# A change to a kernel

A Trainium2 kernel in Tile for eight cores. Each change is traced through the code before it is run; then its result is given, and at the end why.

## The reference

~~~python
import numpy as np
import jax
import jax.numpy as jnp
def _softmax(x, axis=-1):
    return jax.nn.softmax(x, axis=axis)
def _gelu(x):
    return jax.nn.gelu(x, approximate=True)
def _silu(x):
    return jax.nn.silu(x)
def _sigmoid(x):
    return jax.nn.sigmoid(x)
def _layernorm(x, axis=-1, eps=1e-05):
    m = jnp.mean(x, axis=axis, keepdims=True)
    v = jnp.var(x, axis=axis, keepdims=True)
    return (x - m) / jnp.sqrt(v + eps)
def _scatter_add(tgt, idx, src, axis=0):
    return tgt.at[idx].add(src)
def _segment_sum(src, seg, n):
    return jax.ops.segment_sum(src, seg, n)
kernel_name = 'mk_xattn_ffn_d1_seqx_r4_f427bd'
def setup_float32(seed: int=0):
    np.random.seed(seed)
    _w = jnp.asarray
    def _rec_inputs():
        import jax
        import jax.numpy as jnp
        _rk = jax.random.key(0)
        x = -0.0002928 + 1 * jax.random.normal(jax.random.fold_in(_rk, 1), (16, 128, 256), jnp.float32)
        _lenS = 128 - jax.random.randint(jax.random.fold_in(_rk, 7), (16,), 0, max(1, 128 // 4) + 1, jnp.int32)
        _lenS2 = 128 - jax.random.randint(jax.random.fold_in(_rk, 8), (16,), 0, max(1, 128 // 4) + 1, jnp.int32)
        _ctx_1024P = jax.random.normal(jax.random.fold_in(_rk, 11), (16, 16, 256), jnp.float32)
        _ctx_1024c = jax.random.dirichlet(jax.random.fold_in(_rk, 511), 0.3 * jnp.ones((16,), jnp.float32), (16, 128))
        _ctx_1024t = jnp.einsum('bsk,bkd->bsd', _ctx_1024c, _ctx_1024P)
        _ctx_1024t = _ctx_1024t * jax.lax.rsqrt(jnp.mean(jnp.square(_ctx_1024t)) + 1e-12) * 0.953939
        ctx_1024 = -1.39393e-06 + 0.999914 * (_ctx_1024t + 0.3 * jax.random.normal(jax.random.fold_in(_rk, 611), (16, 128, 256), jnp.float32))
        return (x, ctx_1024)
    x, ctx_1024 = _rec_inputs()
    def _L0_xattn_setup():
        import jax, jax.numpy as jnp
        import numpy as np
        EMBED = 256
        HEADS = 16
        HIDDEN = 256
        HEAD_DIM = EMBED // HEADS
        key = jax.random.key(0)
        ks = jax.random.split(key, 9)
        s = 1.0 / np.sqrt(HIDDEN)
        return {'q': jax.random.normal(ks[0], (2, 512, HIDDEN), jnp.float32), 'k': jax.random.normal(ks[1], (2, 512, HIDDEN), jnp.float32), 'v': jax.random.normal(ks[2], (2, 512, HIDDEN), jnp.float32), 'wq': jax.random.normal(ks[3], (HIDDEN, EMBED), jnp.float32) * s, 'bq': jax.random.normal(ks[4], (EMBED,), jnp.float32) * s, 'wk': jax.random.normal(ks[5], (HIDDEN, EMBED), jnp.float32) * s, 'bk': jax.random.normal(ks[6], (EMBED,), jnp.float32) * s, 'wv': jax.random.normal(ks[7], (HIDDEN, EMBED), jnp.float32) * s, 'bv': jax.random.normal(ks[8], (EMBED,), jnp.float32) * s}
    _L0_xattn_all = _L0_xattn_setup()
    _L0_xattn_in = {k: v for k, v in _L0_xattn_all.items() if k in ('wq', 'bq', 'wk', 'bk', 'wv', 'bv')}
    del _L0_xattn_all
    def _L0_ffn_setup():
        import jax, jax.numpy as jnp
        import numpy as np
        N_EMBED = 256
        FFN_HIDDEN = 1024
        NUM_EXPERTS = 8
        TOP_K = 2
        key = jax.random.key(0)
        ks = jax.random.split(key, 8)
        d, f, E = (N_EMBED, FFN_HIDDEN, NUM_EXPERTS)
        s_d = 1.0 / np.sqrt(d)
        s_f = 1.0 / np.sqrt(f)
        return {'x': jax.random.normal(ks[0], (2, 512, d), dtype=jnp.float32), 'Wg': jax.random.uniform(ks[1], (d, E), jnp.float32, -s_d, s_d), 'bg': jax.random.uniform(ks[2], (E,), jnp.float32, -s_d, s_d), 'W1': jax.random.uniform(ks[3], (E, d, f), jnp.float32, -s_d, s_d), 'b1': jax.random.uniform(ks[4], (E, f), jnp.float32, -s_d, s_d), 'W2': jax.random.uniform(ks[5], (E, f, d), jnp.float32, -s_f, s_f), 'b2': jax.random.uniform(ks[6], (E, d), jnp.float32, -s_f, s_f)}
    _L0_ffn_all = _L0_ffn_setup()
    _L0_ffn_in = {k: v for k, v in _L0_ffn_all.items() if k in ('Wg', 'bg', 'W1', 'b1', 'W2', 'b2')}
    del _L0_ffn_all
    return {'x': x, 'ctx_1024': ctx_1024, 'L0_xattn_wq': _L0_xattn_in['wq'], 'L0_xattn_bq': _L0_xattn_in['bq'], 'L0_xattn_wk': _L0_xattn_in['wk'], 'L0_xattn_bk': _L0_xattn_in['bk'], 'L0_xattn_wv': _L0_xattn_in['wv'], 'L0_xattn_bv': _L0_xattn_in['bv'], 'L0_ffn_Wg': _L0_ffn_in['Wg'], 'L0_ffn_bg': _L0_ffn_in['bg'], 'L0_ffn_W1': _L0_ffn_in['W1'], 'L0_ffn_b1': _L0_ffn_in['b1'], 'L0_ffn_W2': _L0_ffn_in['W2'], 'L0_ffn_b2': _L0_ffn_in['b2']}
def reference_float32(x, ctx_1024, L0_xattn_wq, L0_xattn_bq, L0_xattn_wk, L0_xattn_bk, L0_xattn_wv, L0_xattn_bv, L0_ffn_Wg, L0_ffn_bg, L0_ffn_W1, L0_ffn_b1, L0_ffn_W2, L0_ffn_b2):
    import jax
    import jax.numpy as jnp
    def _L0_xattn_ref(q, k, v, wq, bq, wk, bk, wv, bv):
        import jax, jax.numpy as jnp
        import numpy as np
        EMBED = 256
        HEADS = 16
        HIDDEN = 256
        HEAD_DIM = EMBED // HEADS
        B = q.shape[0]
        def split_heads(x):
            return x.reshape(B, -1, HEADS, HEAD_DIM).transpose(0, 2, 1, 3)
        qh = split_heads(q @ wq + bq)
        kh = split_heads(k @ wk + bk)
        vh = split_heads(v @ wv + bv)
        scale = 1.0 / np.sqrt(HEAD_DIM).astype(np.float32)
        scores = jnp.einsum('bhqd,bhkd->bhqk', qh, kh) * scale
        probs = jax.nn.softmax(scores, axis=-1)
        out = jnp.einsum('bhqk,bhkd->bhqd', probs, vh)
        return out.transpose(0, 2, 1, 3).reshape(B, -1, EMBED)
    def _L0_ffn_ref(x, Wg, bg, W1, b1, W2, b2):
        import jax, jax.numpy as jnp
        import numpy as np
        N_EMBED = 256
        FFN_HIDDEN = 1024
        NUM_EXPERTS = 8
        TOP_K = 2
        gate_scores = jax.nn.softmax(x @ Wg + bg, axis=-1)
        topk_scores, topk_idx = jax.lax.top_k(gate_scores, TOP_K)
        topk_scores = topk_scores / (jnp.sum(topk_scores, axis=-1, keepdims=True) + 1e-08)
        onehot = jax.nn.one_hot(topk_idx, NUM_EXPERTS, dtype=x.dtype)
        combine_w = jnp.einsum('bsk,bske->bse', topk_scores, onehot)
        output = jnp.zeros_like(x)
        for e in range(NUM_EXPERTS):
            h = jax.nn.gelu(x @ W1[e] + b1[e])
            y = h @ W2[e] + b2[e]
            output = output + y * combine_w[..., e:e + 1]
        return output
    x = x + _L0_xattn_ref(_layernorm(x, axis=-1), ctx_1024, ctx_1024, L0_xattn_wq, L0_xattn_bq, L0_xattn_wk, L0_xattn_bk, L0_xattn_wv, L0_xattn_bv)
    x = x + _L0_ffn_ref(_layernorm(x, axis=-1), L0_ffn_Wg, L0_ffn_bg, L0_ffn_W1, L0_ffn_b1, L0_ffn_W2, L0_ffn_b2)
    return x
_drawn_inputs = setup_float32
def setup_float32(seed=0):
    import zlib
    import numpy as np
    out = dict(_drawn_inputs(seed))
    spreads = {}
    factors = {'L0_xattn_bq': 3.251, 'L0_xattn_bk': 8.0, 'L0_ffn_b1': 6.962, 'L0_ffn_b2': 4.934}
    for name, (base, spread) in spreads.items():
        noise = np.random.default_rng([zlib.crc32(name.encode()), seed]).standard_normal(out[name].shape)
        drawn = base * np.exp(spread * noise) if base else spread * noise
        out[name] = jnp.asarray(drawn.astype(out[name].dtype))
    for name, factor in factors.items():
        out[name] = (out[name] * factor).astype(out[name].dtype)
    return out
def setup_inputs():
    return {k: jnp.asarray(v).astype(jnp.bfloat16) for k, v in setup_float32(0).items()}
def reference(**inputs):
    out = reference_float32(**{k: v.astype(jnp.float32) for k, v in inputs.items()})
    return jax.tree.map(lambda v: v.astype(jnp.bfloat16), out)
~~~

## The kernel

This version passes the check below. Parts that the changes do not touch are left out, as marked.

~~~python
import contextlib
import concourse.bass as bass
import concourse.tile as tile
from concourse import dve_ops
from concourse import mybir
from concourse.libnrt import (
    PhysicalAddress,
    get_dma_mask_from_physical,
    logical_to_physical_core_id,
)
F32 = mybir.dt.float32
BF16 = mybir.dt.bfloat16
I32 = mybir.dt.int32
U32 = mybir.dt.uint32
ALU = mybir.AluOpType
ACT = mybir.ActivationFunctionType
AX = mybir.AxisListType
ENG = mybir.EngineType
NE = 8
WIN = 256
def input_shard_spec():
    cores = ("core_a", "core_b", "hbm")
    return {"x": (cores, None, None), "ctx_1024": (cores, None, None)}
def kernel(tc, ins, outs):
    nc = tc.nc
    out = outs[0]
    x_d, ctx_d = ins["x"], ins["ctx_1024"]
    nosync = mybir.DependencyInfo(
        mybir.DependencyClass.NoSync, mybir.DependencyReason.DATA
    )
    def after(inst, dep):
        tc.add_manual_dep(inst.ins, dep.ins.name, nosync, reason="shape register")
    with contextlib.ExitStack() as st:
# ... lines 34 to 36 left out
        def sb(shape, dt, name):
            return cst.tile(shape, dt, name=name)
        def tmp(shape, name, dt=F32):
            return wrk.tile(shape, dt, name=name)
        kpn = "(k p) n -> p k n"
        x_sb = sb([128, 2, 256], BF16, "x_sb")
        nc.sync.dma_start(x_sb[:], x_d[:, :, :].rearrange("b t d -> t b d"))
        c_sb = sb([128, 2, 256], BF16, "c_sb")
        nc.scalar.dma_start(c_sb[:], ctx_d[:, :, :].rearrange("b t d -> t b d"))
        wkn = sb([128, 2, 256], BF16, "wkn")
        nc.sync.dma_start(wkn[:], ins["L0_xattn_wk"][:, :].rearrange(kpn, p=128))
        wqn = sb([128, 2, 256], BF16, "wqn")
        nc.scalar.dma_start(wqn[:], ins["L0_xattn_wq"][:, :].rearrange(kpn, p=128))
        nc.scalar.preload_act_table(ACT.Exp)
        wv = sb([128, 2, 256], BF16, "wv")
        nc.sync.dma_start(wv[:], ins["L0_xattn_wv"][:, :].rearrange(kpn, p=128))
        bv_b = sb([128, 256], BF16, "bv_b")
        nc.sync.dma_start(bv_b[:], ins["L0_xattn_bv"][:].partition_broadcast(128))
        wg_bf = sb([128, 2, 8], BF16, "wg_bf")
        nc.scalar.dma_start(wg_bf[:], ins["L0_ffn_Wg"][:, :].rearrange(kpn, p=128))
        bg_b = sb([128, 8], BF16, "bg_b")
        nc.sync.dma_start(bg_b[:], ins["L0_ffn_bg"][:].partition_broadcast(128))
        b1n = sb([128, 128], BF16, "b1n")
        nc.scalar.dma_start(
            b1n[0:64, :], ins["L0_ffn_b1"][:, :].rearrange("e (a p) -> (e a) p", p=128)
        )
        w1 = [sb([128, 2, 1024], BF16, f"w1_{e}") for e in range(NE)]
        w2 = [sb([128, 8, 256], BF16, f"w2_{e}") for e in range(NE)]
        for e in range(NE):
            nc.sync.dma_start(w1[e][:], ins["L0_ffn_W1"][e, :, :].rearrange(kpn, p=128))
        for e in range(NE):
            nc.sync.dma_start(w2[e][:], ins["L0_ffn_W2"][e, :, :].rearrange(kpn, p=128))
        ident = sb([128, 128], BF16, "ident")
        nc.gpsimd.memset(ident[:], 0.0)
        nc.gpsimd.affine_select(
            out=ident[:], in_=ident[:], compare_op=ALU.not_equal, fill=1.0, base=0,
            pattern=[[-1, 128]], channel_multiplier=1,
        )
        bqrow = sb([128, 16, 32], BF16, "bqrow")
        nc.vector.memset(bqrow[:], 0.0)
        nc.gpsimd.dma_start(
            bqrow[0:1, :, 0:16], ins["L0_xattn_bq"][:].rearrange("(o h d) -> o h d", o=1, d=16)
        )
        warm_w = sb([128, 512], BF16, "warm_w")
        nc.vector.memset(warm_w[:], 0.5)
        mhalf = sb([128, 2], F32, "mhalf")
        nc.gpsimd.memset(mhalf[:], -0.5)
        wk = sb([128, 2, 16, 32], BF16, "wk")
        wq = sb([128, 2, 16, 32], BF16, "wq")
# ... lines 86 to 90 left out
        for b in range(2):
            nc.vector.memset(negm[b][0][:], 0.0)
            nc.gpsimd.memset(negm[b][1][:], 0.0)
        kc = sb([1, 4], I32, "kc")
        for i, v in enumerate((1, WIN, 2, 4)):
            nc.gpsimd.memset(kc[0:1, i:i + 1], v)
        v_sb = sb([128, 2, 16, 17], BF16, "v_sb")
        nc.gpsimd.memset(v_sb[:, :, :, 16:17], 1.0)
        selm = sb([128, 4, 4], BF16, "selm")
        nc.gpsimd.memset(selm[:], 0.0)
        nc.gpsimd.affine_select(
            out=selm[:], in_=selm[:], compare_op=ALU.not_equal, fill=1.0, base=0,
            pattern=[[-32, 4], [-1, 4]], channel_multiplier=1,
        )
        x1 = sb([128, 2, 256], F32, "x1")
        cT = sb([128, 2, 256], BF16, "cT")
        xT = sb([128, 2, 256], BF16, "xT")
# ... lines 108 to 111 left out
        pT = sb([128, 2, 4, 4, 128], BF16, "pT")
        x1T = sb([128, 2, 2, 128], F32, "x1T")
        x2 = sb([128, 2, 256], BF16, "x2")
        lg = sb([128, 2, 8], F32, "lg")
        mask = sb([128, 2, 8], F32, "mask")
        b1T = sb([128, 64], BF16, "b1T")
        m2 = sb([128, 2, 2, 8], BF16, "m2")
        rk = sb([128, 2, 8], F32, "rk")
        nb = sb([128, 2], F32, "nb")
        mx = sb([128, 2, 8], F32, "mx")
        mi = sb([128, 2, 8], U32, "mi")
        wgc = sb([128, 2, 8], F32, "wgc")
        hv = "p k (h d) -> p k h d"
        def bs(b):
            return slice(b * 128, (b + 1) * 128)
        def loads(ap, eng, lo, hi):
            _, vals = nc.values_load_multi_w_load_instructions(
                ap, engines=[eng], min_val=lo, max_val=hi,
                skip_runtime_bounds_check_because="token counts of 256 tokens",
            )
            return vals
        with tc.psum_pool(name="pa", bufs=1, reuse_waits="tile") as pa:
            def bank(i, dt=F32):
                n = 512 if dt == F32 else 1024
                return pa.tile([128, n], dt, name=f"bank{i}", tag=f"k{i}", bufs=1)
            def keep_busy(tile_, n, heads=16):
                for _ in range(n):
                    nc.tensor.matmul(
                        tile_[:, 0:heads * 32], lhsT=warm_w[:, 0:128], rhs=warm_w[:, 0:heads * 32],
                        start=True, stop=True,
                    )
# ... lines 143 to 148 left out
            def stats(b):
                nc.vector.bn_aggr(mva[:, b, :], s6[b][:])
                nc.vector.tensor_scalar(
                    vea[:, b:b + 1], mva[:, b, 1:2], 1e-5, None, op0=ALU.add
                )
                return nc.gpsimd.tensor_tensor(
                    rsa[:, b:b + 1], vea[:, b:b + 1], mhalf[:, 0:1], op=ALU.pow
                )
            def normed(b):
                nc.vector.tensor_scalar(
                    xn[:, b, :], x_sb[:, b, :], mva[:, b, 0:1], rsa[:, b:b + 1],
                    op0=ALU.subtract, op1=ALU.mult,
                )
# ... lines 162 to 168 left out
            def later(inst):
                after(inst, pow1)
            identf = sb([128, 128], F32, "identf")
# ... lines 172 to 209 left out
            def proj(w, g, k):
                return w[:, k, 4 * g:4 * g + 4, :].rearrange("p h d -> p (h d)")
            def keys(b, ps, groups):
                for g in groups:
                    for k in range(2):
                        nc.tensor.matmul(
                            ps[:, g * 128:(g + 1) * 128], lhsT=proj(wk, g, k), rhs=cT[:, k, bs(b)],
                            start=k == 0, stop=k == 1,
                        )
            def flip(b, i):
                tp = bank(i, BF16)
                for k in range(2):
                    nc.tensor.transpose(
                        tp[:, k * 128:(k + 1) * 128], xn[:, b, k * 128:(k + 1) * 128], ident[:]
                    )
                nc.vector.tensor_copy(
                    xT[:, :, bs(b)], tp[:, 0:256].rearrange("p (k n) -> p k n", k=2)
                )
# ... lines 228 to 240 left out
            def scores(b, tags, warm=0):
                sbk = [bank(t) for t in tags]
                keep_busy(sbk[0], warm)
                for g in range(4):
                    for j in range(4):
                        r = slice(32 * j, 32 * j + 16)
                        nc.tensor.matmul(
                            sbk[j][:, g * 128:(g + 1) * 128], lhsT=qT[r, b, g, :], rhs=kT[r, b, g, :],
                            start=True, stop=True,
                        )
                return sbk
            def maxes(b, p, sbk):
                for j in (2 * p, 2 * p + 1):
                    nc.vector.tensor_reduce(
                        negm[b][p][:, j, 0:4], sbk[j][:].rearrange("p (g n) -> p g n", g=4),
                        axis=AX.X, op=ALU.max, negate=True,
                    )
            def flip_max(b, p, i, copy):
                tp = bank(i, BF16)
                nc.tensor.transpose(
                    tp[:, 0:128], negm[b][p][:].rearrange("p a c -> p (a c)"), ident[:]
                )
                r = slice(64 * p, 64 * p + 64)
                copy(mT[r, b, :], tp[r, 0:128])
            def shifted(b, p, tbk, groups):
                for g in groups:
                    for i in range(2):
                        j = 2 * p + i
                        r = slice(32 * j, 32 * j + 16)
                        rr = slice(32 * j, 32 * j + 32)
                        o = tbk[i][:, g * 128:(g + 1) * 128]
                        nc.tensor.matmul(
                            o, lhsT=selm[rr, j, g:g + 1].to_broadcast([32, 128]), rhs=mT[rr, b, :],
                            start=True, stop=False,
                        )
                        nc.tensor.matmul(
                            o, lhsT=kT[r, b, g, :], rhs=qT[r, b, g, :], start=False, stop=True
                        )
            def exp(b, p, i, tbk):
                nc.scalar.activation(
                    pT[:, b, 2 * p + i, :, :], tbk[i][:].rearrange("p (g n) -> p g n", g=4), ACT.Exp
                )
            def values(b, po, js):
                pov = po[:, 0:272].rearrange("p (h d) -> p h d", h=16)
                for j in js:
                    for g in range(4):
                        nc.tensor.matmul(
                            pov[:, 4 * g + j, :], lhsT=pT[:, b, j, g, :],
                            rhs=v_sb[:, b, 4 * g + j, :], start=True, stop=True,
                        )
                return pov.rearrange("p (g j) d -> p g j d", j=4)
            mvf = sb([128, 2, 2], F32, "mvf")
            rsf = sb([128, 2], F32, "rsf")
            at = [tmp([128, 4, 4, 16], f"at{b}") for b in range(2)]
            f6 = [tmp([128, 6 * (b + 1)], f"fs{b}") for b in range(2)]
            ve = [tmp([128, 1], f"fve{b}") for b in range(2)]
            rd = [tmp([128, 4, 4], f"rd{b}") for b in range(2)]
            def attended(b, pov, js):
                pv = pov[:, :, js, :]
                r = rd[b][:, :, js]
                yield nc.vector.reciprocal(r, pv[:, :, :, 16])
                n = js.stop - js.start
                a_ = at[b][:, :, js, :]
                yield nc.vector.tensor_tensor(
                    a_, pv[:, :, :, 0:16], r[:, :, :, None].to_broadcast([128, 4, n, 16]),
                    op=ALU.mult,
                )
                gj = "p (g j d) -> p g j d"
                yield nc.vector.tensor_tensor(
                    x1[:, b, :].rearrange(gj, g=4, j=4)[:, :, js, :], a_,
                    xb[:, b, :].rearrange(gj, g=4, j=4)[:, :, js, :], op=ALU.add,
                )
            def moments(b):
                if b == 0:
                    yield nc.vector.bn_stats(f6[b][:], x1[:, b, :])
                yield nc.vector.bn_aggr(mvf[:, b, :], f6[b][:])
                v = nc.vector.tensor_scalar(ve[b][:], mvf[:, b, 1:2], 1e-5, None, op0=ALU.add)
                nc.gpsimd.tensor_tensor(rsf[:, b:b + 1], ve[b][:], mhalf[:, 0:1], op=ALU.pow)
                yield v
            def gate_flip(b, i):
                xp = bank(i)
                for k in range(2):
                    nc.tensor.transpose(
                        xp[:, k * 128:(k + 1) * 128], x1[:, b, k * 128:(k + 1) * 128], identf[:]
                    )
                (nc.scalar.copy if b else nc.vector.tensor_copy)(
                    x1T[:, b, :, :], xp[:, 0:256].rearrange("p (k n) -> p k n", k=2)
                )
            def gate_mm(b, i):
                gp_ = bank(i)
                for k in range(2):
                    nc.tensor.matmul(
                        gp_[:, 0:8], lhsT=x1T[:, b, k, :], rhs=wgc[:, k, :],
                        start=k == 0, stop=k == 1,
                    )
                return gp_
            def top2(b, gp_):
                yield nc.vector.scalar_tensor_tensor(
                    lg[:, b, :], in0=gp_[:, 0:8], scalar=rsf[:, b:b + 1], in1=bg_b[:],
                    op0=ALU.mult, op1=ALU.add,
                )
                yield nc.vector.max(mx[:, b, :], lg[:, b, :])
                yield nc.vector.max_index(mi[:, b, :], mx[:, b, :], lg[:, b, :])
                yield nc.vector.tensor_tensor(
                    m2[:, b, :, :], mi[:, b, 0:2][:, :, None].to_broadcast([128, 2, 8]),
                    io8[:, None, :].to_broadcast([128, 2, 8]), op=ALU.is_equal,
                )
                yield nc.vector.tensor_tensor(
                    mask[:, b, :], m2[:, b, 0, :], m2[:, b, 1, :], op=ALU.add
                )
            def norm2(b):
                nc.vector.scalar_tensor_tensor(
                    nb[:, b:b + 1], in0=mvf[:, b, 0:1], scalar=-1.0, in1=rsf[:, b:b + 1],
                    op0=ALU.mult, op1=ALU.mult,
                )
                nc.scalar.activation(
                    x2[:, b, :], x1[:, b, :], ACT.Identity, bias=nb[:, b:b + 1],
                    scale=rsf[:, b:b + 1],
                )
            def rank(o, m, b, start, stop):
                for i in range(2):
                    nc.tensor.matmul(
                        o, lhsT=m[:], rhs=m2[:, b, i, :], start=start and i == 0,
                        stop=stop and i == 1,
                    )
            def run(*gens):
                gens = list(gens)
                while gens:
                    for g in list(gens):
                        if next(g, None) is None:
                            gens.remove(g)
            def windows(e):
                for b in range(2):
                    window(b, e)
            def window(b, e, raw=None):
                n = 128 * (b + 1)
                if raw is None:
                    nc.vector.tensor_scalar(
                        pm[:, b, e, 0:n], io1[:, 0:n], rk[:, b, e:e + 1], None, op0=ALU.is_equal
                    )
                else:
                    nc.vector.tensor_scalar(
                        pm[:, b, e, 0:n], io1[:, 0:n], raw[:, e:e + 1], mask[:, b, e:e + 1],
                        op0=ALU.is_equal, op1=ALU.mult,
                    )
            keep_busy(wb, 1)
            ps = bank(2)
            keys(0, ps, [0, 1])
            flip(0, 3)
            keys(0, ps, [2, 3])
            nc.scalar.copy(kT[:, 0, :, :], ps[:].rearrange("p (g n) -> p g n", g=4))
            normed(1)
            queries(0, 0)
            flip(1, 5)
            ps = bank(4)
            keys(1, ps, range(4))
            nc.scalar.copy(kT[:, 1, :, :], ps[:].rearrange("p (g n) -> p g n", g=4))
            vps = bank(6)
            def v_mm(b):
                for k in range(2):
                    nc.tensor.matmul(
                        vps[:, b * 256:(b + 1) * 256], lhsT=cT[:, k, bs(b)],
                        rhs=wv[:, k, :], start=k == 0, stop=k == 1,
                    )
            v_mm(0)
            s0 = scores(0, [2, 3, 5, 7])
            v_mm(1)
            nc.scalar.copy(
                v_sb[:, :, :, 0:16], vps[:].rearrange("p (b h d) -> p b h d", b=2, h=16)
            )
            queries(1, 1)
            maxes(0, 0, s0)
            maxes(0, 1, s0)
            keep_busy(bank(0), 1)
            flip_max(0, 0, 2, nc.scalar.copy)
            s1 = scores(1, [0, 4, 1, 6])
            maxes(1, 0, s1)
            maxes(1, 1, s1)
            t0a = [bank(2), bank(3)]
            shifted(0, 0, t0a, range(4))
            flip_max(0, 1, 5, nc.scalar.copy)
            wb = bank(7)
            keep_busy(wb, 1)
            exp(0, 0, 0, t0a)
            t0b = [bank(5), bank(7)]
            shifted(0, 1, t0b, range(4))
            exp(0, 0, 1, t0a)
            flip_max(1, 0, 0, nc.scalar.copy)
            wb = bank(4)
            keep_busy(wb, 2)
            po0 = bank(2)
            v0 = values(0, po0, [0])
            t1a = [bank(0), bank(4)]
            shifted(1, 0, t1a, range(4))
            for i in range(2):
                exp(0, 1, i, t0b)
            flip_max(1, 1, 1, nc.vector.tensor_copy)
            values(0, po0, [1])
            for i in range(2):
                exp(1, 0, i, t1a)
            po0b = bank(3)
            v0b = values(0, po0b, [2, 3])
            wgm = po0b[:, 504:512]
            for k in range(2):
                nc.tensor.matmul(
                    wgm, lhsT=ones[:], rhs=wg_bf[:, k, :], start=k == 0, stop=k == 1
                )
            t1b = [bank(1), bank(6)]
            shifted(1, 1, t1b, range(4))
            for i in range(2):
                exp(1, 1, i, t1b)
            nc.scalar.preload_act_table(ACT.Gelu_apprx_tanh)
            wb = bank(7)
            po1 = bank(5)
            v1 = values(1, po1, [0])
            keep_busy(wb, 1)
            values(1, po1, [1])
            run(attended(0, v0, slice(0, 2)))
            run(attended(0, v0b, slice(2, 4)))
            for k in range(2):
                nc.vector.scalar_tensor_tensor(
                    wgc[:, k, :], in0=wgm, scalar=-1.0 / 256, in1=wg_bf[:, k, :],
                    op0=ALU.mult, op1=ALU.add,
                )
            mom0 = moments(0)
            run(attended(1, v1, slice(0, 2)), mom0)
            x1j = x1[:, 1, :].rearrange("p (g j d) -> p g j d", g=4, j=4)
            keep_busy(wb, 1)
            gate_flip(0, 2)
            keep_busy(wb, 1)
            po1b = bank(0)
            v1b = values(1, po1b, [2])
            keep_busy(wb, 1)
            values(1, po1b, [3])
            nc.vector.bn_stats(f6[1][:, 0:6], x1j[:, :, 0:2, :])
            run(attended(1, v1b, slice(2, 4)))
            nc.vector.bn_stats(f6[1][:, 6:12], x1j[:, :, 2:4, :])
            keep_busy(wb, 1)
            g0 = gate_mm(0, 5)
            keep_busy(wb, 2)
            run(moments(1), top2(0, g0))
            gate_flip(1, 1)
            keep_busy(wb, 2)
            norm2(0)
            b1p = bank(0, BF16)
            nc.tensor.transpose(b1p[:, 0:128], b1n[:], ident[:])
            nc.scalar.copy(b1T[:], b1p[:, 0:64])
            g1 = gate_mm(1, 6)
            one_pe = loads(kc[0:1, 0:1], ENG.PE, 1, 256)[0]
            one_x, win_x, two_x, four_x = loads(kc[0:1, :], ENG.Activation, 1, 256)
            rk0p = bank(2)
            rank(rk0p[:, 0:8], utri, 0, True, True)
            cntp = bank(3)
            rank(cntp[:, 0:8], ones, 0, True, False)
            rk1p = bank(4)
            rank(rk1p[:, 0:8], ones, 0, True, False)
            keep_busy(wb, 3)
            t2 = top2(1, g1)
            next(t2)
            nc.vector.tensor_tensor(rk[:, 0, :], rk0p[:, 0:8], mask[:, 0, :], op=ALU.mult)
            next(t2)
            norm2(1)
            next(t2)
            window(0, 0)
            next(t2)
            next(t2)
            rank(cntp[:, 0:8], ones, 1, False, True)
            rank(rk1p[:, 0:8], utri, 1, False, True)
            ex = tmp([128, 2, 8], "ex")
            nc.vector.tensor_tensor(
                ex[:], lg[:], mx[:, :, 0:1].to_broadcast([128, 2, 8]), op=ALU.subtract
            )
            th = tmp([128, 2, 8], "th")
# ... lines 514 to 516 left out
            window(1, 0, rk1p)
            nc.vector.tensor_tensor(rk[:, 1, :], rk1p[:, 0:8], mask[:, 1, :], op=ALU.mult)
            window(0, 1)
            window(1, 1)
# ... lines 521 to 526 left out
        ) as cc, tc.psum_pool(name="pf", bufs=1, reuse_waits="tile") as pf:
# ... lines 528 to 530 left out
            yl = [sb([128, 512 + WIN], BF16, f"yl{i}") for i in range(2)]
            last = slice(256, 512)
            yps = [pf.tile([128, 2, WIN], F32, name=f"yps{i}", tag=f"yp{i}", bufs=1) for i in range(2)]
            for i in range(2):
                nc.tensor.matmul(
                    yps[i][:].rearrange("p a n -> p (a n)"), lhsT=ident[:],
                    rhs=warm_w[:], start=True, stop=True,
                )
            pe_sh = [nc.tensor.shape_register(e) for e in range(NE)]
            pe_bc = [nc.tensor.shape_register(8 + e) for e in range(NE)]
            ac_x = [nc.scalar.shape_register(e) for e in range(NE)]
            ac_h = [nc.scalar.shape_register(8 + e) for e in range(NE)]
# ... lines 543 to 549 left out
            def dve_shapes(e):
                m = nc.vector.move_shape(
                    [dv_h[e], dv_b[e], dv_h[e + 1], dv_b[e + 1]],
                    [
                        [(1, cnt_dve[e]), (WIN, 4)], [(0, cnt_dve[e]), (1, 4)],
                        [(1, cnt_dve[e + 1]), (WIN, 4)], [(0, cnt_dve[e + 1]), (1, 4)],
                    ],
                )
                mv_dv[e] = mv_dv[e + 1] = m
            def set_shapes(e):
                m = nc.tensor.move_shape(
                    [pe_sh[e], pe_bc[e], pe_sh[e + 1], pe_bc[e + 1]],
                    [
                        [(one_pe, cnt_pe[e])], [(0, cnt_pe[e])],
                        [(one_pe, cnt_pe[e + 1])], [(0, cnt_pe[e + 1])],
                    ],
                )
                mv_pe.extend([m, m])
                m = nc.scalar.move_shape(
                    [ac_x[e], ac_h[e], ac_x[e + 1], ac_h[e + 1]],
                    [
                        [(one_x, cnt_act[e]), (win_x, two_x)], [(one_x, cnt_act[e]), (win_x, four_x)],
                        [(one_x, cnt_act[e + 1]), (win_x, two_x)],
                        [(one_x, cnt_act[e + 1]), (win_x, four_x)],
                    ],
                )
                mv_x.extend([m, m])
            def gather(e):
                xg = pf.tile([128, 2, WIN], F32, name="xg", tag="one", bufs=2)
                for dk in range(2):
                    for b in range(2):
                        m = nc.tensor.matmul(
                            xg[:, dk, :].shape_from_register(pe_sh[e]),
                            lhsT=x2[:, b, dk * 128:(dk + 1) * 128],
                            rhs=pm[:, b, e, :].shape_from_register(pe_sh[e]),
                            start=b == 0, stop=b == 1,
                        )
                        after(m, mv_pe[e])
                a = nc.scalar.activation(
                    xe[e][:].shape_from_register(ac_x[e]), xg[:].shape_from_register(ac_x[e]), ACT.Copy
                )
                after(a, mv_x[e])
            def gelu(e, lo, src):
                a = nc.scalar.activation(
                    h[e][:, lo:lo + 4, :].shape_from_register(ac_h[e]),
                    src.shape_from_register(ac_h[e]), ACT.Gelu_apprx_tanh,
                )
                after(a, mv_x[e])
            def layer1(e):
                for hf in range(2):
                    hp = pf.tile([128, 4, WIN], F32, name="hp", tag="two", bufs=2)
                    lo = 4 * hf
                    for i in range(4):
# ... lines 603 to 612 left out
                        for k in range(2):
                            m = nc.tensor.matmul(
                                hp[:, i, :].shape_from_register(pe_sh[e]),
                                lhsT=w1[e][:, k, fb * 128:(fb + 1) * 128],
# ... lines 617 to 634 left out
            def y_of(e, db):
                return yps[db][:, e % 2, :] if e < NE - 1 else y7[db][:]
            def layer2(e):
                for db in range(2):
                    for fb in range(8):
                        m = nc.tensor.matmul(
                            y_of(e, db).shape_from_register(pe_sh[e]),
                            lhsT=w2[e][:, fb, db * 128:(db + 1) * 128],
# ... lines 643 to 646 left out
                if e < 2:
                    nc.scalar.copy(ys[0][:, bass.ds(off_act[e], WIN)], y_of(e, 0))
                else:
                    nc.vector.tensor_copy(
                        (ys, yl)[e == NE - 1][0][:, bass.ds(off_dve[e], WIN)], y_of(e, 0)
                    )
            def layer2_out(e):
                nc.scalar.copy((ys, yl)[e == NE - 1][1][:, bass.ds(off_act[e], WIN)], y_of(e, 1))
            V = nc.vector
            cw = sb([128, 2, 8], F32, "cw")
            ps_ = tmp([128, 2, 8], "posm")
            ph, pt = tmp([128, 2], "ph"), tmp([128, 2], "pt")
            pc = tmp([128, 2, 2], "pc")
            phl = sb([128, 2, 2, 512], BF16, "phl")
            dx = tmp([128, 2, 8], "dx")
            zs, es, rdn = tmp([128, 2], "zs"), tmp([128, 2], "es"), tmp([128, 2], "rdn")
            em, ch = tmp([128, 2, 8], "em"), tmp([128, 2, 8], "ch")
            chs, cts = tmp([128, 2], "chs"), tmp([128, 2], "cts")
            cum = tmp([128, 8], "cum")
            def wide(ap):
                return ap[:, :, None].to_broadcast([128, 2, 8])
            def one_hots(b, i):
                V.tensor_scalar(
                    phl[:, b, i, :], ios[:], pc[:, b, i:i + 1], None, op0=ALU.is_equal
                )
            xh = sb([128, 256], BF16, "xh")
            xl = sb([128, 256], BF16, "xl")
            nc.gpsimd.tensor_copy(xh[:], x1[:, 1, :])
            nc.gpsimd.tensor_tensor(xl[:], x1[:, 1, :], xh[:], op=ALU.subtract)
            set_shapes(0)
            gather(0)
            gather(1)
            cnt_pe += loads(ci[0:1, 2:8], ENG.PE, 1, 256)
            cnt_act += loads(ci[0:1, 2:8], ENG.Activation, 1, 256)
            V.tensor_tensor_scan(cum[:], ones[:, 0:8], cnt[:], 0.0, op0=ALU.mult, op1=ALU.add)
            V.tensor_scalar(dx[:], th[:], -1.0, 1.0, op0=ALU.mult, op1=ALU.add)
            V.tensor_tensor(off[:], cum[:], cnt[:], op=ALU.subtract)
            windows(3)
            V.tensor_copy(ci[0:1, 8:16], off[0:1, :])
            V.reciprocal(dx[:], dx[:])
            V.tensor_tensor(
                ps_[:], rk[:], off[:, None, :].to_broadcast([128, 2, 8]), op=ALU.add
            )
            windows(4)
            layer1(0)
            set_shapes(2)
            gather(2)
            off_act = loads(ci[0:1, 8:16], ENG.Activation, 0, 512)
            V.scalar_tensor_tensor(
                ex[:], in0=th[:], scalar=1.0, in1=dx[:], op0=ALU.add, op1=ALU.mult
            )
            V.tensor_tensor(ps_[:], ps_[:], mask[:], op=ALU.mult)
            windows(5)
            off_dve = (None, None) + tuple(loads(ci[0:1, 10:16], ENG.DVE, 0, 512))
            cnt_dve = (None,) * 3 + tuple(loads(ci[0:1, 3:8], ENG.DVE, 1, 256))
            V.tensor_reduce(zs[:], ex[:], axis=AX.X, op=ALU.add)
            V.tensor_reduce(ph[:], ps_[:], axis=AX.X, op=ALU.max)
            V.tensor_tensor(em[:], ex[:], mask[:], op=ALU.mult)
            V.tensor_reduce(pt[:], ps_[:], axis=AX.X, op=ALU.add)
            V.tensor_scalar(pc[:, :, 0], ph[:], -257.0, None, op0=ALU.add)
            V.tensor_reduce(es[:], em[:], axis=AX.X, op=ALU.add)
            V.scalar_tensor_tensor(
                pc[:, :, 1], in0=pt[:], scalar=-257.0, in1=ph[:], op0=ALU.add, op1=ALU.subtract
            )
            windows(6)
# ... lines 712 to 716 left out
            V.scalar_tensor_tensor(
                es[:], in0=zs[:], scalar=1e-8, in1=es[:], op0=ALU.mult, op1=ALU.add
            )
            V.tensor_tensor(ch[:], ps_[:], wide(ph), op=ALU.is_equal)
            windows(7)
            V.reciprocal(rdn[:], es[:])
            one_hots(0, 0)
            V.tensor_tensor(cw[:], em[:], wide(rdn), op=ALU.mult)
            one_hots(0, 1)
            V.tensor_tensor(ch[:], ch[:], cw[:], op=ALU.mult)
            V.tensor_reduce(cts[:], cw[:], axis=AX.X, op=ALU.add)
            V.tensor_reduce(chs[:], ch[:], axis=AX.X, op=ALU.add)
            nc.gpsimd.tensor_copy(cwb[:, :, 0:8], cw[:])
            layer1(2)
            set_shapes(6)
# ... lines 732 to 736 left out
            one_hots(1, 1)
            V.tensor_tensor(tci[:, :, 1, 1], cts[:], chs[:], op=ALU.subtract)
            dve_shapes(3)
            layer1(3)
            gather(5)
            tcp = pf.tile([128, 4, 2], F32, name="tcp", tag="one", bufs=2)
# ... lines 743 to 755 left out
            cTp = pf.tile([128, 2, 128], BF16, name="cTp", tag="one", bufs=2)
# ... lines 757 to 770 left out
            def weights(s):
                nc.vector.tensor_scalar(
                    sm[:, s, :], io1[:], tcs[:, s, 0:1], tcs[:, s, 1:2],
                    op0=ALU.is_equal, op1=ALU.mult,
                )
            layer1(6)
# ... lines 777 to 787 left out
            y7 = [pf.tile([128, WIN], F32, name=f"y7{db}", tag="one", bufs=2) for db in range(2)]
            for db in range(2):
                nc.tensor.matmul(
                    y7[db][:], lhsT=ident[:], rhs=warm_w[:, 0:WIN], start=True, stop=True
                )
            layer2(7)
            layer2_out(7)
            o_sb = [sb([128, 256], BF16, f"o_sb{b}") for b in range(2)]
            acc = [pf.tile([128, 256], F32, name=f"acc{b}", tag=f"yp{b}", bufs=1) for b in range(2)]
            ysl = sb([128, 4, 256], BF16, "ysl")
            def put(b, lhsT, rhs, start=False, stop=False):
                nc.tensor.matmul(acc[b][:], lhsT=lhsT, rhs=rhs, start=start, stop=stop)
            def slots(t, tiles):
                for i, s in enumerate(tiles):
                    for db in range(2):
                        nc.tensor.transpose(
                            t[:, i, db, :], (ys, yl)[s > 1][db][:, s * 128:(s + 1) * 128], ident[:]
                        )
            def combine(b, tiles, stop=False):
                for s in tiles:
                    put(b, sm[:, s, b * 128:(b + 1) * 128], ysl[:, s, :], stop=stop and s == tiles[-1])
            tp = pf.tile([128, 2, 2, 128], BF16, name="tp", tag="two", bufs=2)
# ... lines 810 to 812 left out
            )
            for b in range(2):
                put(b, cwT[:, b, :], b2t[:], start=True)
            put(1, ident[:], xh[:])
            put(1, ident[:], xl[:])
            for s in (2, 3):
                tp = pf.tile(
                    [128, 2, 2, 128], BF16, name="tp", tag="two" if s == 2 else "one", bufs=2
                )
                slots(tp, [s])
                (nc.vector.tensor_copy if s == 3 else nc.scalar.copy)(
                    ysl[:, s, :].rearrange("p (d n) -> p d n", d=2), tp[:, 0, :, :]
                )
            combine(0, [0, 1])
            combine(1, [0, 1])
            combine(0, [2, 3], stop=True)
            combine(1, [2, 3], stop=True)
            ov = out[:, :, :].rearrange("(r b) t d -> b t r d", b=2)
            nc.vector.tensor_tensor(o_sb[0][:], acc[0][:], x1[:, 0, :], op=ALU.add)
            nc.scalar.copy(o_sb[1][:], acc[1][:])
            for arm in tc.SwitchCoreId([ENG.Pool, ENG.SP, ENG.Activation]):
                rank = arm.logical % 8
                root = logical_to_physical_core_id(
                    arm.logical - rank, arm.node_id_4, trn_type="TRN2"
                )
                me = arm.pa.phys
                if rank == 0:
                    cc.wait_entry_barrier(synchronizes=[t[:] for t in every])
                    for b in range(2):
                        nc.sync.dma_start(ov[b, :, 0, :], o_sb[b][:])
                    for r in range(1, 8):
                        p = logical_to_physical_core_id(
                            arm.logical + r, arm.node_id_4, trn_type="TRN2"
                        )
                        inc = bin(get_dma_mask_from_physical(p, root)).count("1")
                        t = every[r - 1]
                        cc.wait_inc(cc.sems[r - 1], 2 * inc, acquire=[t[:]])
                        q = (nc.gpsimd, nc.sync, nc.scalar)[r % 3]
                        q.dma_start(ov[:, :, r, :].rearrange("b t d -> t b d"), t[:])
                else:
                    pa_ = PhysicalAddress.from_phys(root, node_id=arm.node_id_4)
                    for b in range(2):
                        cc.remote_dma(
                            every[rank - 1][:, b, :], o_sb[b][:], remote_sem=cc.sems[rank - 1],
                            pid=pa_.pnc, routing_id=pa_.rid,
                            dma_engine_mask=get_dma_mask_from_physical(me, root),
                        )
~~~

## The check

Each version is built for the chip and then run in the instruction-level simulator with its race detector on. The run must end, and the outputs must be finite and agree with the reference within bounds. A version can fail by a data race, a semaphore race, a deadlock, NaN or inf, wrong values, a read of memory that it has not written, or a refusal by the build. The simulator fills memory that was never written with NaN and refuses most reads of bytes that still belong to an earlier tile. Tile gives a tile its slot at its first write; tiles of one tag take their slots in the order in which the code first writes them, while other ready work may be reordered; a deadlock over slots is found when the kernel is built.

## Change 1, to the kernel above

~~~diff
--- before.py
+++ after.py
@@ -1,4 +1,5 @@
 import contextlib
+import itertools
 import concourse.bass as bass
 import concourse.tile as tile
 from concourse import dve_ops
@@ -53,7 +54,11 @@
         bv_b = sb([128, 256], BF16, "bv_b")
         nc.sync.dma_start(bv_b[:], ins["L0_xattn_bv"][:].partition_broadcast(128))
         wg_bf = sb([128, 2, 8], BF16, "wg_bf")
-        nc.scalar.dma_start(wg_bf[:], ins["L0_ffn_Wg"][:, :].rearrange(kpn, p=128))
+        for k in range(2):
+            nc.scalar.dma_start(
+                wg_bf[:, k, :],
+                ins["L0_ffn_Wg"][:, :].rearrange("(g k q) n -> k g q n", g=4, k=2)[k],
+            )
         bg_b = sb([128, 8], BF16, "bg_b")
         nc.sync.dma_start(bg_b[:], ins["L0_ffn_bg"][:].partition_broadcast(128))
         b1n = sb([128, 128], BF16, "b1n")
@@ -307,7 +312,7 @@
                 )
                 gj = "p (g j d) -> p g j d"
                 yield nc.vector.tensor_tensor(
-                    x1[:, b, :].rearrange(gj, g=4, j=4)[:, :, js, :], a_,
+                    x1[:, b, 64 * js.start:64 * js.stop].rearrange(gj, g=4, j=n), a_,
                     xb[:, b, :].rearrange(gj, g=4, j=4)[:, :, js, :], op=ALU.add,
                 )
             def moments(b):
@@ -317,23 +322,14 @@
                 v = nc.vector.tensor_scalar(ve[b][:], mvf[:, b, 1:2], 1e-5, None, op0=ALU.add)
                 nc.gpsimd.tensor_tensor(rsf[:, b:b + 1], ve[b][:], mhalf[:, 0:1], op=ALU.pow)
                 yield v
-            def gate_flip(b, i):
-                xp = bank(i)
-                for k in range(2):
-                    nc.tensor.transpose(
-                        xp[:, k * 128:(k + 1) * 128], x1[:, b, k * 128:(k + 1) * 128], identf[:]
-                    )
-                (nc.scalar.copy if b else nc.vector.tensor_copy)(
-                    x1T[:, b, :, :], xp[:, 0:256].rearrange("p (k n) -> p k n", k=2)
-                )
-            def gate_mm(b, i):
-                gp_ = bank(i)
-                for k in range(2):
+            def gate_flip(b, k, ps):
+                nc.tensor.transpose(ps, x1[:, b, 128 * k:128 * k + 128], identf[:])
+            def gate_mm(b, gp_, ks):
+                for k in ks:
                     nc.tensor.matmul(
                         gp_[:, 0:8], lhsT=x1T[:, b, k, :], rhs=wgc[:, k, :],
                         start=k == 0, stop=k == 1,
                     )
-                return gp_
             def top2(b, gp_):
                 yield nc.vector.scalar_tensor_tensor(
                     lg[:, b, :], in0=gp_[:, 0:8], scalar=rsf[:, b:b + 1], in1=bg_b[:],
@@ -348,13 +344,17 @@
                 yield nc.vector.tensor_tensor(
                     mask[:, b, :], m2[:, b, 0, :], m2[:, b, 1, :], op=ALU.add
                 )
+            def pl(ap):
+                return ap.rearrange("p (g k q) -> p k g q", k=2, g=4)
+            def x1p(b):
+                return x1[:, b, :].rearrange("p (k g q) -> p k g q", k=2, g=4)
             def norm2(b):
                 nc.vector.scalar_tensor_tensor(
                     nb[:, b:b + 1], in0=mvf[:, b, 0:1], scalar=-1.0, in1=rsf[:, b:b + 1],
                     op0=ALU.mult, op1=ALU.mult,
                 )
                 nc.scalar.activation(
-                    x2[:, b, :], x1[:, b, :], ACT.Identity, bias=nb[:, b:b + 1],
+                    pl(x2[:, b, :]), x1p(b), ACT.Identity, bias=nb[:, b:b + 1],
                     scale=rsf[:, b:b + 1],
                 )
             def rank(o, m, b, start, stop):
@@ -449,46 +449,57 @@
             shifted(1, 1, t1b, range(4))
             for i in range(2):
                 exp(1, 1, i, t1b)
-            nc.scalar.preload_act_table(ACT.Gelu_apprx_tanh)
             wb = bank(7)
             po1 = bank(5)
             v1 = values(1, po1, [0])
             keep_busy(wb, 1)
             values(1, po1, [1])
-            run(attended(0, v0, slice(0, 2)))
-            run(attended(0, v0b, slice(2, 4)))
-            for k in range(2):
-                nc.vector.scalar_tensor_tensor(
-                    wgc[:, k, :], in0=wgm, scalar=-1.0 / 256, in1=wg_bf[:, k, :],
-                    op0=ALU.mult, op1=ALU.add,
-                )
-            mom0 = moments(0)
-            run(attended(1, v1, slice(0, 2)), mom0)
-            x1j = x1[:, 1, :].rearrange("p (g j d) -> p g j d", g=4, j=4)
-            keep_busy(wb, 1)
-            gate_flip(0, 2)
             keep_busy(wb, 1)
             po1b = bank(0)
             v1b = values(1, po1b, [2])
+            xp0 = bank(2)
+            gate_flip(0, 0, xp0[:, 0:128])
+            gate_flip(0, 1, xp0[:, 128:256])
+            values(1, po1b, [3])
+            nc.scalar.copy(x1T[:, 0, :, :], xp0[:, 0:256].rearrange("p (k n) -> p k n", k=2))
+            nc.scalar.preload_act_table(ACT.Gelu_apprx_tanh)
+            run(attended(0, v0, slice(0, 2)))
+            run(attended(0, v0b, slice(2, 4)))
+            def centred():
+                for k in range(2):
+                    yield nc.vector.scalar_tensor_tensor(
+                        wgc[:, k, :], in0=wgm, scalar=-1.0 / 256, in1=wg_bf[:, k, :],
+                        op0=ALU.mult, op1=ALU.add,
+                    )
+            def stats1(k):
+                yield nc.vector.bn_stats(
+                    f6[1][:, 6 * k:6 * k + 6], x1[:, 1, 128 * k:128 * k + 128]
+                )
+            mom0 = moments(0)
+            run(attended(1, v1, slice(0, 2)), itertools.chain(mom0, centred()))
+            run(attended(1, v1b, slice(2, 4)), stats1(0))
+            run(stats1(1))
             keep_busy(wb, 1)
-            values(1, po1b, [3])
-            nc.vector.bn_stats(f6[1][:, 0:6], x1j[:, :, 0:2, :])
-            run(attended(1, v1b, slice(2, 4)))
-            nc.vector.bn_stats(f6[1][:, 6:12], x1j[:, :, 2:4, :])
+            xp1 = [bank(1), bank(6)]
+            gate_flip(1, 0, xp1[0][:, 0:128])
+            g0 = bank(5)
+            gate_mm(0, g0, [0, 1])
+            keep_busy(wb, 2)
+            gate_flip(1, 1, xp1[1][:, 0:128])
+            for k in range(2):
+                nc.scalar.copy(x1T[:, 1, k, :], xp1[k][:, 0:128])
+            g1 = bank(2)
+            gate_mm(1, g1, [0])
             keep_busy(wb, 1)
-            g0 = gate_mm(0, 5)
-            keep_busy(wb, 2)
+            gate_mm(1, g1, [1])
             run(moments(1), top2(0, g0))
-            gate_flip(1, 1)
-            keep_busy(wb, 2)
             norm2(0)
             b1p = bank(0, BF16)
             nc.tensor.transpose(b1p[:, 0:128], b1n[:], ident[:])
             nc.scalar.copy(b1T[:], b1p[:, 0:64])
-            g1 = gate_mm(1, 6)
             one_pe = loads(kc[0:1, 0:1], ENG.PE, 1, 256)[0]
             one_x, win_x, two_x, four_x = loads(kc[0:1, :], ENG.Activation, 1, 256)
-            rk0p = bank(2)
+            rk0p = bank(6)
             rank(rk0p[:, 0:8], utri, 0, True, True)
             cntp = bank(3)
             rank(cntp[:, 0:8], ones, 0, True, False)
@@ -671,8 +682,8 @@
                 )
             xh = sb([128, 256], BF16, "xh")
             xl = sb([128, 256], BF16, "xl")
-            nc.gpsimd.tensor_copy(xh[:], x1[:, 1, :])
-            nc.gpsimd.tensor_tensor(xl[:], x1[:, 1, :], xh[:], op=ALU.subtract)
+            nc.gpsimd.tensor_copy(pl(xh[:]), x1p(1))
+            nc.gpsimd.tensor_tensor(pl(xl[:]), x1p(1), pl(xh[:]), op=ALU.subtract)
             set_shapes(0)
             gather(0)
             gather(1)
@@ -828,7 +839,7 @@
             combine(0, [2, 3], stop=True)
             combine(1, [2, 3], stop=True)
             ov = out[:, :, :].rearrange("(r b) t d -> b t r d", b=2)
-            nc.vector.tensor_tensor(o_sb[0][:], acc[0][:], x1[:, 0, :], op=ALU.add)
+            nc.vector.tensor_tensor(pl(o_sb[0][:]), pl(acc[0][:]), x1p(0), op=ALU.add)
             nc.scalar.copy(o_sb[1][:], acc[1][:])
             for arm in tc.SwitchCoreId([ENG.Pool, ENG.SP, ENG.Activation]):
                 rank = arm.logical % 8
~~~

### Trace

1. Hunks in the diff's order.
 - `import itertools` is added.
 - `wg_bf` arrives by two DMAs, one per plane k, from `"(g k q) n -> k g q n"`.
 - `attended` writes `x1[:, b, 64 * js.start:64 * js.stop]`, a new column order.
 - `gate_flip` takes a plane and a PSUM slice, and its evacuating copy leaves the function. `gate_mm` takes a bank and a list of k.
 - `pl` and `x1p` are new views. `norm2` uses them.
 - The sequence after the last `exp` is rewritten: banks 0, 1, 2, 5, 6, 7, tiles `x1`, `x1T`, `wgc`, `f6`, and the place of the Gelu table preload. `rk0p` moves from bank 2 to bank 6.
 - `xh`, `xl` and the final add into `o_sb[0]` read `x1` through `x1p`.

2. The column order. For `js` = 0:2, n = 2, and the slice is 0:128 = 4·2·16. Head 4g+j, lane d goes to column 32g+16j+d. For `js` = 2:4 the slice is 128:256 and the column is 128+32g+16(j−2)+d. In the original order the column is 64g+16j+d, so with k = j//2 and q = 16(j%2)+d it is 64g+32k+q. Plane k therefore holds original columns 64g+32k+q at 128k+32g+q. `x1p` splits as (k g q) and `pl` as (g k q), both giving p k g q of [128, 2, 4, 32]. The two agree element by element.

3. `wg_bf`. Plane k takes rows 64g+32k+q, and partition 32g+q receives them. This is the same row order that a transpose of x1 columns 128k to 128k+127 puts on partitions, so `gate_mm` pairs matching rows. The sum through `ones` over both planes covers all 256 rows once. The source view is [4, 32, 8] and the destination [128, 8]: 1024 elements each, with unequal rank. The DRAM side may have extra dims, and the SBUF side steps partitions in dim 0 only, as the Trainium skill's DMA page requires. Whether the builder accepts unequal ranks is not shown. This stays a small open risk.

4. Consumers of x1. `norm2` writes `x2` in the original order, so `gather` against W1 is unchanged. `xh`, `xl` and `o_sb[0]` are also written in the original order. `bn_stats` for b = 0 covers all 256 columns, and order does not matter to it. For b = 1, `stats1(0)` reads 0:128 after `attended(1, v1, slice(0, 2))`, and `stats1(1)` reads 128:256 after the second run. Inside `run(attended(1, v1b, ...), stats1(0))` the first half is already complete. These close on the printed order.

5. The rewritten block, issued line by line. After `values(1, po1, [1])` come `keep_busy(wb, 1)`, `po1b = bank(0)` and `v1b = values(1, po1b, [2])`. Then:
 `xp0 = bank(2)`
 `gate_flip(0, 0, xp0[:, 0:128])`
 `gate_flip(0, 1, xp0[:, 128:256])`
 `gate_flip` is a plain function, not a generator, so its transposes are traced at once. Each reads `x1[:, b, 128 * k:128 * k + 128]` with b = 0. Who has written `x1[:, 0, 0:256]` by then?

6. Searching the printed writers of `x1`: the allocation `x1 = sb([128, 2, 256], F32, "x1")`, and the third yield of `attended`. `attended` is a generator; its body runs only under `run`. The first such call, `run(attended(0, v0, slice(0, 2)))`, comes below the two flips, below `values(1, po1b, [3])`, below `nc.scalar.copy(x1T[:, 0, :, :], ...)` and below the preload. In the old code `gate_flip(0, 2)` stood after both `attended(0, ...)` runs. Lines 108 to 111, 162 to 168 and 172 to 209 are left out. They precede the attention values, so nothing printed suggests that they fill `x1`.

7. Could Tile move the transposes behind the add? Dependencies are recorded from the access history in traced order. The transposes find no earlier write of `x1`, and the later add finds them as readers, so it must wait for them (write after read). Reordering may not reverse that pair. The transposes thus read bytes that no instruction has written, on every schedule.

8. Is there a cycle before the read happens? `xp0` needs bank 2, still held by `po0`. The last accessors of `po0` are the reciprocal and the multiply of `attended(0, v0, slice(0, 2))`, traced later. Neither touches `x1`, so they can run before the transposes: values, reciprocal, multiply, release of bank 2, transposes, then the add. No printed edge makes the multiply wait on a transpose, so the slot closes without a loop, given that ready work may be reordered. One uneasy point remains: `x1` receives its slot at its first write, which is that add, and the add waits on the transposes. A build that refuses to schedule a reader of a slotless tile could report the stall as a deadlock. The plain description is still a read of unwritten memory.

9. Consequence if the bytes were let through. The fp32 transposes would move NaN fill into `xp0`, then `x1T[:, 0]`, then `g0` and the gate logits of batch 0. The read comes first, and the NaN follows from it.

10. Remaining banks, briefly. `xp1` takes banks 1 and 6 after `exp(1, 1, i, t1b)`. `g0` takes bank 5 after `attended(1, v1, ...)` has read `po1`. `g1` takes bank 2 after the `xp0` copy. `rk0p` takes bank 6 after the `xp1[1]` copy. `b1p` takes bank 0 after `v1b` is consumed. In each case the earlier accessors are traced above the new tile, so only `xp0` has the inverted order. `gate_mm(1, g1, [0])` and `[1]` have a `keep_busy` between them, but in bank 7. Since `start` clears only its own bank's bits, the group in `g1` survives.

11. Other batch: `gate_flip(1, 0, ...)` and `gate_flip(1, 1, ...)` follow both runs of `attended(1, ...)`, so those reads are of written columns. `wgc` is produced through `centred()` before either `gate_mm`. `itertools.chain(mom0, centred())` yields instructions, not None, so `run` drains it.

12. Weighing. The certain fault is the pair of batch 0 transposes reading `x1[:, 0, :]` ahead of its only printed writer. Below it rank a stall over the slot of `x1`, then a refusal of the unequal DMA shapes. The forecast is a failure on a read of memory never written.

Verdict before the run: it reads memory that it has not written, or goes out of bounds (chance of passing: 4 in 100).

### Result

The version produced NaN or inf.

~~~text
concourse.bass_interp.WorkerFailure: Worker process crashed during simulation: 1 (exit code 1), 2 (exit code 1), 3 (exit code 1), 4 (exit code 1), 5 (exit code 1), 6 (exit code 1), 7 (exit code 1), 8 (exit code 1)
Worker 1 raised bass_rust.NonfiniteError: bank2_536 has 32768 nan elements, 100%
(The other workers' errors are in this exception's `raised`, and on stderr.)
~~~

## Trying a fix

Steps 5 to 7 found it: `bank2_536` is `xp0`, and its 32768 NaN elements are the 128 × 256 that the two batch 0 `gate_flip` calls fill. The repair traces both `attended(0, ...)` runs above `xp0`, which keeps the new banks and flip order.

~~~diff
--- before.py
+++ after.py
@@ -458,4 +458,6 @@
             po1b = bank(0)
             v1b = values(1, po1b, [2])
+            run(attended(0, v0, slice(0, 2)))
+            run(attended(0, v0b, slice(2, 4)))
             xp0 = bank(2)
             gate_flip(0, 0, xp0[:, 0:128])
@@ -464,6 +466,4 @@
             nc.scalar.copy(x1T[:, 0, :, :], xp0[:, 0:256].rearrange("p (k n) -> p k n", k=2))
             nc.scalar.preload_act_table(ACT.Gelu_apprx_tanh)
-            run(attended(0, v0, slice(0, 2)))
-            run(attended(0, v0b, slice(2, 4)))
             def centred():
                 for k in range(2):
~~~

Both halves of `x1[:, 0, :]` now have writers traced before the flips, and the reads of `po0` precede the tile that takes bank 2. The moved runs depend only on values already issued, so no slot cycle appears. The run reached simulation, so the two `wg_bf` DMAs were accepted. What remains is a hidden fault in the permuted views or in a left-out reader of `x1`; the printed ones agree. Chance of passing: 90 in 100.

The patched version passed the check.

The run confirms that the batch 0 flips now read written columns and that nothing else the check looks for fails; the patched version was not run on a chip. It cures the fault: the two hunks are one move of both `attended(0, ...)` runs, and they add only the order that the data needs. The new banks, column order and preload place stay.

## Why change 1 failed

The rule is that Tile orders accesses as they are traced, so a reader traced before its writer is never held back for it. It comes from the dependency tracking that Tile does and from the printed code, where the body of `attended` is traced only when `run` drives it. Before the change `gate_flip(0, 2)` stood below both `attended(0, ...)` runs, which protected it.

A chip would be harmed too (not run): the batch 0 gate logits would come from whatever those bytes of `x1` held, whether finite or not.

The trace in hindsight. The forecast was right that the version fails and why, but step 12 and the verdict expected the read of unwritten memory itself to be reported, while the check reported NaN. Steps 5 to 7 decided it, and they hold. Step 9 foresaw the NaN in `xp0`. The results settle two doubts: the unequal DMA shapes of step 3 and the slot stall of step 8 did not stop the build, since the workers were simulating, and the patched version passed with those DMAs unchanged. Step 6 rested partly on left-out lines when it took them to hold no write of `x1[:, 0, :]`. The pass of the patched version, which leaves them alone, agrees with it.

To carry over. When a change moves a consumer within a Tile kernel whose producers are Python generators, find the `run` call that drives the write and check that it is traced above the moved read.
